# A change to a kernel

A Trainium2 kernel in raw Bass. Each change is traced through the code before it is run; then its result is given, and at the end why.

## The inputs

The reference program's inputs, by name, type and shape:

~~~text
x: float32 [32, 256, 256, 4]
cls_tok: float32 [1, 1, 256]
L0_tok_W: float32 [512, 4]
L0_tok_b: float32 [512]
L0_attn_in_w: float32 [4, 256, 1024]
L0_attn_conv_w: float32 [4, 512, 4]
L0_attn_conv_b: float32 [4, 512]
L0_attn_A_log: float32 [4, 512, 16]
L0_attn_xd_w: float32 [4, 512, 32]
L0_attn_xB_w: float32 [4, 512, 16]
L0_attn_xC_w: float32 [4, 512, 16]
L0_attn_dtp_w: float32 [4, 32, 512]
L0_attn_dtp_b: float32 [4, 512]
L0_attn_D: float32 [4, 512]
L0_attn_out_w: float32 [4, 512, 256]
L0_attn_ln_g: float32 [4, 256]
L0_attn_ln_b: float32 [4, 256]
L0_attn_merge_w: float32 [512, 256]
L0_ffn_sW1: float32 [256, 256]
L0_ffn_sb1: float32 [256]
L0_ffn_sW2: float32 [256, 128]
L0_ffn_sb2: float32 [128]
L0_ffn_sW3: float32 [128, 256]
L0_ffn_sb3: float32 [256]
L0_ffn_eW1: float32 [4, 256, 128]
L0_ffn_eb1: float32 [4, 128]
L0_ffn_eW2: float32 [4, 128, 64]
L0_ffn_eb2: float32 [4, 64]
L0_ffn_eW3: float32 [4, 64, 256]
L0_ffn_eb3: float32 [4, 256]
L0_ffn_gW: float32 [256, 4]
L0_ffn_gb: float32 [4]
L1_attn_Wq: float32 [256, 256]
L1_attn_Wk: float32 [256, 256]
L1_attn_Wv: float32 [256, 256]
L1_ffn_attention_mask: float32 [8, 1, 1, 4096]
L1_ffn_wr: float32 [256, 1]
L1_ffn_br: float32 [1]
L1_ffn_w1: float32 [256, 1024]
L1_ffn_b1: float32 [1024]
L1_ffn_w2: float32 [1024, 256]
L1_ffn_b2: float32 [256]
~~~

## The kernel

This version passes the check below. Parts that the changes do not touch are left out, as marked.

~~~python
import concourse.bass as bass
from concourse import mybir
from contextlib import ExitStack
F32 = mybir.dt.float32
ALU = mybir.AluOpType
ACT = mybir.ActivationFunctionType
AX = mybir.AxisListType
P = 128
NBATCH, S, DM = 32, 257, 256
BANK = 512
NB = 2
T = NB * S
GROUPS = NBATCH // NB
CM = DM // P
DI, NST, RNK, KW = 512, 16, 32, 4
CI = DI // P
NU = 2
PAIRS = NST // NU
UNITS = CI * PAIRS
NHB, NDA = 4, 4
AHEAD = NDA - 1
BLOCK_OF_JOB = (0, 2, 1, 3)
EPS = 1e-5
LN_SLACK = 2.0 ** -23
def mamba_phase(nc, a, h_mid, bc_dram):
    norm = ["cen0", "cen1", "var"]
    conv = ["xs0", "xs1", "cv0", "cv1", "xs2", "xs3", "cv2", "cv3"]
    gates_of_job = ["z0", "z1", "z2", "z3"]
    def preparation(jj, tokens):
        steps = norm + (["t0", "t1"] if tokens else []) + conv + ["xp", "dt0", "dt1", "dt2", "dt3"]
        return [(name, 4 if name in ("t0", "t1") else jj) for name in steps]
    def one_job(jj, more):
        keys = [("tmean", 4)] if jj == 3 and more else []
        keys += [("o0", jj - 1), ("o1", jj - 1)]
        keys += [("tvar", 4)] if jj == 3 and more else []
        keys += [("m0", 3), ("m1", 3)] if jj == 4 else []
        keys += [(name, jj) for name in gates_of_job]
        return keys + (preparation(jj + 1, jj == 2 and more) if more or jj < 3 else [])
    first_keys = [(name, 0) for name in ["t0", "t1", "tmean", "tvar"]] + preparation(0, False)
    first_keys += [(name, 0) for name in gates_of_job] + preparation(1, False)
    body_keys = [key for jj in (1, 2, 3, 4) for key in one_job(jj, True)]
    final_keys = [key for jj in (1, 2, 3) for key in one_job(jj, False)] + [("o0", 3), ("o1", 3), ("m0", 3), ("m1", 3)]
    n_first, n_body = len(first_keys), len(body_keys)
    assert n_first % 2 == 0 and n_body % 2 == 0
    slots = {key: i for i, key in enumerate(first_keys + body_keys)}
    final_slots = {key: n_first + i for i, key in enumerate(final_keys)}
    def is_final(g):
        return isinstance(g, int) and g == GROUPS - 1
    def slot(name, g, jj):
        return final_slots.get((name, jj), slots.get((name, jj))) if is_final(g) else slots[name, jj]
    def gates_at(jj):
        return 8 if jj == 4 else 5
    def norm_at(jj):
        return 12 if jj == 4 else 8
    def conv_at(jj):
        return 15 if jj in (2, 4) else 14
    norms = {("tok", 0): 0, ("job", 0): 1, ("job", 1): 2}
    for key in [("job", 2), ("job", 3), ("tok", 4), ("job", 4), ("job", 5)]:
        norms[key] = len(norms)
    def job_count(g, jj, per_job, k):
        return g * (4 * per_job) + (jj * per_job + k)
    def nth(name, g, jj):
        return g * (n_body // 2) + (slot(name, g, jj) // 2 + 1)
    def positive(count):
        return not isinstance(count, int) or count > 0
    registers = {}
    def in_registers(eng, *values):
        held = []
        for i, value in enumerate(values):
            if not isinstance(value, int):
                register = registers.get((eng.engine, i)) or eng.alloc_register(f"wait_value{i}")
                registers[eng.engine, i] = register
                eng.reg_mov(register, value)
                value = register
            held.append(value)
        return held
    with ExitStack() as ctx:
        def sb(name, shape):
            return ctx.enter_context(nc.sbuf_tensor(name, shape, F32))
        def sem(name):
            return ctx.enter_context(nc.semaphore(name))
# ... lines 82 to 122 left out
        delta = sb("delta", [P, CI, NB, S])
        u_buf = sb("u_buf", [P, 2, NB, S])
        decay = sb("decay", [P, NDA, NU, NB, S])
        hb = sb("hb", [P, NHB, NU, NB, S])
        b_all = sb("b_all", [P, PAIRS, NU, NB, S])
        c_all = sb("c_all", [P, PAIRS, NU, NB, S])
        sz = sb("sz", [P, CI, NB, S])
        y_ps = [ctx.enter_context(nc.psum_tensor(f"y_ps{i}", [P, NB, BANK], F32)) for i in range(2)]
        w_ps = [ctx.enter_context(nc.psum_tensor(f"w_ps{i}", [P, NB, BANK], F32)) for i in range(2)]
        consts_loaded = sem("consts_loaded")
        zeros_set = sem("zeros_set")
        ident_set = sem("ident_set")
        centre_set = sem("centre_set")
        setup_pe = sem("setup_pe")
        setup_act = sem("setup_act")
        in_w_loaded = sem("in_w_loaded")
        out_w_loaded = sem("out_w_loaded")
        x_loaded = [sem(f"x_loaded{i}") for i in range(2)]
        x_used = sem("x_used")
        work_full = [sem(f"work_full{i}") for i in range(2)]
        work_read = [sem(f"work_read{i}") for i in range(2)]
        h_cur_copied = sem("h_cur_copied")
        x0_ready = sem("x0_ready")
        x_b_copied = sem("x_b_copied")
        squared = sem("squared")
        rstd_ready = sem("rstd_ready")
        xhat_ready = sem("xhat_ready")
        xn_ready = sem("xn_ready")
        diag_ready = sem("diag_ready")
        bc_stored = sem("bc_stored")
        bc_loaded = [sem(f"bc_loaded{i}") for i in range(PAIRS)]
        sp_abs = sem("sp_abs")
        sp_exp = sem("sp_exp")
        sp_logs = sem("sp_logs")
        sp_sums = sem("sp_sums")
        delta_ready = sem("delta_ready")
        u_ready = sem("u_ready")
        decays_ready = sem("decays_ready")
        b_done = sem("b_done")
        scan_done = sem("scan_done")
        c_done = sem("c_done")
        skip_diag_ready = sem("skip_diag_ready")
        y_added = sem("y_added")
        yz_ready = sem("yz_ready")
        h_mid_stored = sem("h_mid_stored")
        n_const_dmas = CI + 1 + 1 + NB * CM + 4 * 7
        def on(jj, u):
            return jj + u // UNITS, u % UNITS
        def banks(name, g, jj):
            return w_ps[slot(name, g, jj) % 2]
        def full_of(name, g, jj):
            return work_full[slot(name, g, jj) % 2]
        def read_of(name, g, jj):
            return work_read[slot(name, g, jj) % 2]
        def stream(jj):
            return x_b if jj % 2 else x_f
        def run(eng, lead_in, period, tail):
            lead_in()
            period(0, 0, True, False)
            with eng.Fori(0, GROUPS - 1) as g:
                for jj in (1, 2, 3, 4):
                    period(g, jj, False, False)
            for jj in (1, 2, 3):
                period(GROUPS - 1, jj, False, jj == 3)
            tail(GROUPS - 1)
        block = ctx.enter_context(nc.Block())
        @block.sync
        def _(sp):
            def const(dst, src):
                sp.dma_start(dst, src, allow_slow_non_contiguous=True).then_inc(consts_loaded, 16)
            def load_weights(jj):
                k = BLOCK_OF_JOB[jj % 4]
                sp.dma_start(in_w[:, :, :], a["L0_attn_in_w"][k].rearrange("(c p) n -> p c n", p=P)).then_inc(in_w_loaded, 16)
                for name, lo, hi in (("xd_w", 0, RNK), ("xB_w", RNK, RNK + NST), ("xC_w", RNK + NST, RNK + 2 * NST)):
                    sp.dma_start(xp_w[:, :, lo:hi], a[f"L0_attn_{name}"][k].rearrange("(c p) n -> p c n", p=P),
                                 allow_slow_non_contiguous=True).then_inc(in_w_loaded, 16)
                sp.dma_start(dt_w[:, :], a["L0_attn_dtp_w"][k]).then_inc(in_w_loaded, 16)
            def load_out_w(jj):
                sp.dma_start(out_w[:, :, :], a["L0_attn_out_w"][BLOCK_OF_JOB[jj % 4]].rearrange("(c p) n -> p c n", p=P)
                             ).then_inc(out_w_loaded, 16)
            def bring_bc(g, jj):
                sp.wait_ge(read_of("xp", g, jj), nth("xp", g, jj))
                rows = bc_dram[jj % 2]
                sp.dma_start(rows, dtbc[RNK:, :, :].rearrange("r b s -> r (b s)")).then_inc(bc_stored, 16)
                for n in range(PAIRS):
                    counts = in_registers(sp, job_count(g, jj, 16, 16), job_count(g, jj - 1, UNITS, 3 * PAIRS + n + 1))
                    if n == 0:
                        sp.wait_ge(bc_stored, counts[0])
                    if positive(counts[1]):
                        sp.wait_ge(c_done, counts[1])
                    for dst, first_row in ((b_all, 0), (c_all, NST)):
                        r = first_row + NU * n
                        sp.dma_start(dst[:, n, :, :, :].rearrange("p n b s -> p (n b s)"),
                                     rows[r:r + NU, :].rearrange("r t -> (r t)").partition_broadcast(P)
                                     ).then_inc(bc_loaded[n], 16)
            def store_h(g):
                sp.wait_ge(read_of("m1", g, 3), nth("m1", g, 3))
                for c in range(CM):
                    sp.dma_start(h_mid[c, :, bass.ds(g * NB, NB), :], h_cur[:, c, :, :]).then_inc(h_mid_stored, 16)
            def lead_in():
# ... lines 223 to 233 left out
                    for dst, name in ((conv_b, "conv_b"), (dtp_b, "dtp_b"), (d_skip, "D"), (ln_g, "ln_g"), (ln_b, "ln_b")):
                        const(dst[:, k, :], a[f"L0_attn_{name}"][k].rearrange("(c p) -> p c", p=P))
                load_weights(0)
                bring_bc(0, 0)
            def period(g, jj, first, last):
                if not first:
                    sp.wait_ge(full_of("o1", g, jj - 1), nth("o1", g, jj - 1))
                load_out_w(jj)
                if jj == 4:
                    store_h(g)
                if not last:
                    sp.wait_ge(full_of("z3", g, jj), nth("z3", g, jj))
                    load_weights(jj + 1)
                    bring_bc(g, jj + 1)
            def tail(g):
                store_h(g)
                sp.wait_ge(h_mid_stored, GROUPS * CM * 16)
            run(sp, lead_in, period, tail)
        @block.gpsimd
        def _(pool):
            pool.memset(xs_pad[:, :, :, :], 0.0).then_inc(zeros_set, 1)
            pool.memset(decay[:, :, :, :, :], 0.0).then_inc(zeros_set, 1)
            pool.memset(mean_w[:, :], 1.0 / DM).then_inc(zeros_set, 1)
            pool.memset(tok_mean[:, :], 1.0 / DI).then_inc(zeros_set, 1)
            pool.memset(eps_t[:, :], EPS).then_inc(zeros_set, 1)
            pool.memset(sq_bias[:, :], -0.75 * 3 ** -0.5).then_inc(zeros_set, 1)
            pool.memset(ident[:, :], 0.0).then_inc(ident_set, 1)
            pool.wait_ge(ident_set, 1)
            pool.affine_select(out=ident[:, :], in_=ident[:, :], compare_op=ALU.not_equal, fill=1.0, base=0,
                               pattern=[[-1, P]], channel_multiplier=1).then_inc(ident_set, 1)
            def load_x(g, jj):
                for n in range(8):
                    c, b, half = n // 4, n // 2 % 2, n % 2
                    if positive(g * 8 + 8 * (jj // 4) + n - 1):
                        pool.wait_ge(x_used, g * 8 + 8 * (jj // 4) + n - 1)
                    src = a["x"][bass.ds(g * NB + (jj // 4 * NB + b), 1), half * P:(half + 1) * P, c * P:(c + 1) * P, :]
                    pool.dma_start(x_in[:, n % 2, :, :], src.rearrange("o i j f -> (o i) j f")).then_inc(x_loaded[n % 2], 16)
            def period(g, jj, first, last):
                if jj == 2 and not is_final(g):
                    load_x(g, 4)
            run(pool, lambda: load_x(0, 0), period, lambda g: None)
        @block.scalar
        def _(act):
            func = nc.scalar.activation
            def tokens(g, jj, c):
                act.wait_ge(full_of(f"t{c}", g, jj), nth(f"t{c}", g, jj))
                w = banks(f"t{c}", g, jj)
                func(h_next[:, c, :, 1:S], w[:, :, 1:S], ACT.Identity, bias=tok_wb[:, 4:5]).then_inc(read_of(f"t{c}", g, jj), 1)
            def copy_h(g, jj):
                act.wait_ge(read_of("t1", g, jj), nth("t1", g, jj))
                if positive((g + jj // 4) * (16 * CM)):
                    act.wait_ge(h_mid_stored, (g + jj // 4) * (16 * CM))
                func(h_cur[:, :, :, :], h_next[:, :, :, :], ACT.Identity).then_inc(h_cur_copied, 1)
            def square_tokens(g, jj):
                act.wait_ge(read_of("tmean", g, jj), nth("tmean", g, jj))
                for c in range(CM):
                    last = func(sq[:, c, :, :], cen[:, c, :, :], ACT.Square)
                last.then_inc(squared, 1)
            def centred(g, jj):
                if positive(job_count(g, jj - 1, CI, CI)):
                    act.wait_ge(delta_ready, job_count(g, jj - 1, CI, CI))
                act.wait_ge(full_of("cen0", g, jj), nth("cen0", g, jj))
                func(sq[:, 0, :, :], banks("cen0", g, jj)[:, :, 0:S], ACT.Square)
                func(cen[:, 0, :, :], banks("cen0", g, jj)[:, :, 0:S], ACT.Identity, scale=-1.0).then_inc(read_of("cen0", g, jj), 1)
                act.wait_ge(full_of("cen1", g, jj), nth("cen1", g, jj))
                func(sq[:, 1, :, :], banks("cen1", g, jj)[:, :, 0:S], ACT.Square).then_inc(squared, 1)
                func(cen[:, 1, :, :], banks("cen1", g, jj)[:, :, 0:S], ACT.Identity, scale=-1.0).then_inc(read_of("cen1", g, jj), 1)
            def inverse_deviation(kind, g, jj):
                name = "tvar" if kind == "tok" else "var"
                act.wait_ge(full_of(name, g, jj), nth(name, g, jj))
                w = banks(name, g, jj)
                func(rstd[:, :, :], w[:, :, 0:S], ACT.Ln, bias=eps_t[:, 0:1]).then_inc(read_of(name, g, jj), 1)
                act.wait_ge(read_of(name, g, jj), nth(name, g, jj))
                func(rstd[:, :, :], rstd[:, :, :], ACT.Exp, scale=-0.5).then_inc(rstd_ready, 1)
            def gain_and_bias(g, jj):
                k = BLOCK_OF_JOB[jj % 4]
                act.wait_ge(xhat_ready, job_count(g, jj, 1, 1))
                for c in range(CM):
                    last = func(xn[:, c, :, :], cen[:, c, :, :], ACT.Identity, scale=ln_g[:, k, c:c + 1],
                                bias=ln_b[:, k, c:c + 1])
                last.then_inc(xn_ready, 1)
            def start_backward(g, jj):
                act.wait_ge(x0_ready, g + jj // 4 + 1)
                if jj > 1:
                    act.wait_ge(full_of("m1", g, jj - 2), nth("m1", g, jj - 2))
                for c in range(CM):
                    last = func(x_b[:, c, :, :], x_f[:, c, :, ::-1], ACT.Identity)
                last.then_inc(x_b_copied, 1)
            def conv_input(g, jj, c):
                k = BLOCK_OF_JOB[jj % 4]
                act.wait_ge(full_of(f"xs{c}", g, jj), nth(f"xs{c}", g, jj))
                w = banks(f"xs{c}", g, jj)
                func(xs_pad[:, c % 2, :, KW - 1:], w[:, :, 0:S], ACT.Identity).then_inc(read_of(f"xs{c}", g, jj), 1)
                for tap in range(KW):
                    last = func(conv_diag[:, c % 2, tap, :], ident[:, :], ACT.Identity, scale=conv_w[:, k, c, tap:tap + 1])
                last.then_inc(diag_ready, 1)
            def conv_output(g, jj, c):
                k = BLOCK_OF_JOB[jj % 4]
                act.wait_ge(full_of(f"cv{c}", g, jj), nth(f"cv{c}", g, jj))
                w = banks(f"cv{c}", g, jj)
                if c == 0:
                    if positive(job_count(g, jj - 2, CI, CI)):
                        act.wait_ge(yz_ready, job_count(g, jj - 2, CI, CI))
                func(xc[:, jj % 2, c, :, :], w[:, :, 0:S], ACT.Silu, bias=conv_b[:, k, c:c + 1]).then_inc(read_of(f"cv{c}", g, jj), 1)
            def projections(g, jj):
                act.wait_ge(full_of("xp", g, jj), nth("xp", g, jj))
                w = banks("xp", g, jj)
                if positive(job_count(g, jj - 1, 16, 16)):
                    act.wait_ge(bc_stored, job_count(g, jj - 1, 16, 16))
                func(dtbc[:, :, :], w[0:RNK + 2 * NST, :, 0:S], ACT.Identity).then_inc(read_of("xp", g, jj), 1)
            def softplus_parts(g, jj, c):
                k = BLOCK_OF_JOB[jj % 4]
                act.wait_ge(full_of(f"dt{c}", g, jj), nth(f"dt{c}", g, jj))
                w = banks(f"dt{c}", g, jj)
                if positive(job_count(g, jj, CI, c - 1)):
                    act.wait_ge(delta_ready, job_count(g, jj, CI, c - 1))
                func(sp_e[c % 2], w[:, :, 0:S], ACT.Abs, bias=dtp_b[:, k, c:c + 1]).then_inc(sp_abs, 1)
                func(sp_r[c % 2], w[:, :, 0:S], ACT.Relu, bias=dtp_b[:, k, c:c + 1]).then_inc(read_of(f"dt{c}", g, jj), 1)
                act.wait_ge(sp_abs, job_count(g, jj, CI, c + 1))
                func(sp_e[c % 2], sp_e[c % 2], ACT.Exp, scale=-1.0).then_inc(sp_exp, 1)
                act.wait_ge(sp_exp, job_count(g, jj, CI, c + 1))
                func(sp_q[c % 2], sp_e[c % 2], ACT.Square, scale=3 ** -0.5, bias=sq_bias[:, 0:1])
            def softplus_logs(g, jj, c):
                for i in (c, c + 1):
                    func(sp_l[i % 2], sp_e[i % 2], ACT.Ln, bias=1.0).then_inc(sp_logs, 1)
            def gate(g, jj, c):
                act.wait_ge(full_of(f"z{c}", g, jj), nth(f"z{c}", g, jj))
                w = banks(f"z{c}", g, jj)
                func(sz[:, c, :, :], w[:, :, 0:S], ACT.Silu).then_inc(read_of(f"z{c}", g, jj), 1)
            def skip_weights(g, jj, c):
                jj, c = jj + c // CI, c % CI
                k = BLOCK_OF_JOB[jj % 4]
                if positive(job_count(g, jj, UNITS, PAIRS * (c - 1) + 1)):
                    act.wait_ge(y_added, job_count(g, jj, UNITS, PAIRS * (c - 1) + 1))
                func(skip_diag[:, :], ident[:, :], ACT.Identity, scale=d_skip[:, k, c:c + 1]).then_inc(skip_diag_ready, 1)
            def stream_out(g, jj, c):
                name = f"o{c}"
                act.wait_ge(full_of(name, g, jj), nth(name, g, jj))
                w = banks(name, g, jj)
                if jj % 4 == 0:
                    act.wait_ge(x_b_copied, g + jj // 4 + 1)
                dst = o_f if jj % 4 == 2 else stream(jj)
                func(dst[:, c, :, :], w[:, :, 0:S], ACT.Identity).then_inc(read_of(name, g, jj), 1)
            def decays(g, jj, u):
                jj, u = on(jj, u)
                c, n = u // PAIRS, u % PAIRS
                k = BLOCK_OF_JOB[jj % 4]
                if n == 0:
                    act.wait_ge(delta_ready, job_count(g, jj, CI, c + 1))
                if positive(job_count(g, jj, UNITS, u + 1 - NDA)):
                    act.wait_ge(scan_done, job_count(g, jj, UNITS, u + 1 - NDA))
                for i in range(NU):
                    last = func(decay[:, u % NDA, i, :, 1:S], delta[:, c, :, 1:S], ACT.Exp,
                                scale=neg_a[:, k, c, NU * n + i:NU * n + i + 1])
                last.then_inc(decays_ready, 1)
# ... lines 389 to 414 left out
            def prepare_front(g, jj):
                centred(g, jj)
                inverse_deviation("job", g, jj)
                gain_and_bias(g, jj)
            def prepare_back(g, jj):
                for c in (0, 2):
                    conv_input(g, jj, c)
                    conv_input(g, jj, c + 1)
                    conv_output(g, jj, c)
                    conv_output(g, jj, c + 1)
                projections(g, jj)
            def period(g, jj, first, last):
                for u in range(UNITS):
                    if not (last and u + AHEAD >= UNITS):
                        decays(g, jj, u + AHEAD)
                    if u % PAIRS == 5 and not (last and u > 3 * PAIRS):
                        skip_weights(g, jj, u // PAIRS + 1)
                    if u == 0:
                        softplus_parts(g, jj, 3)
                    if u == 1:
                        softplus_logs(g, jj, 2)
                    if u in (4 + (jj == 3), 5 + (jj == 3)) and not first:
                        stream_out(g, jj - 1, u - 4 - (jj == 3))
                    if jj == 3 and not last:
                        if u == 4:
                            square_tokens(g, 4)
                        if u == 6:
                            inverse_deviation("tok", g, 4)
                    if jj == 0 and u == 6 or jj == 4 and u == 8:
                        start_backward(g, jj + 1)
                    if u in (gates_at(jj) + 2, gates_at(jj) + 4):
                        c = u - gates_at(jj) - 2
                        gate(g, jj, c)
                        gate(g, jj, c + 1)
                    if jj == 4 and u == 11:
                        copy_h(g, 4)
                    if last:
                        continue
                    if u == norm_at(jj) + 1:
                        centred(g, jj + 1)
                    if u == norm_at(jj) + 2:
                        inverse_deviation("job", g, jj + 1)
                    if u == (15 if jj == 4 else 12):
                        gain_and_bias(g, jj + 1)
                    if jj == 2 and not is_final(g) and u in (13, 15):
                        tokens(g, 4, (u - 13) // 2)
                    if u in (conv_at(jj) - (conv_at(jj) == 14), conv_at(jj) + 5):
                        c = 2 if u > conv_at(jj) else 0
                        conv_input(g, jj + 1, c)
                        conv_input(g, jj + 1, c + 1)
                    if u in (conv_at(jj) + 3, conv_at(jj) + 8):
                        c = (u - conv_at(jj) - 3) // 5 * 2
                        conv_output(g, jj + 1, c)
                        conv_output(g, jj + 1, c + 1)
                    if u == conv_at(jj) + 10:
                        projections(g, jj + 1)
                    if u in (26, 27):
                        softplus_parts(g, jj + 1, u - 26)
                    if u == 27:
                        softplus_logs(g, jj + 1, 0)
                    if u == 31:
                        softplus_parts(g, jj + 1, 2)
            def tail(g):
                stream_out(g, 3, 0)
                stream_out(g, 3, 1)
            run(act, lead_in, period, tail)
        @block.vector
        def _(dve):
            def centre(g, jj):
                dve.wait_ge(full_of("tmean", g, jj), nth("tmean", g, jj))
                w = banks("tmean", g, jj)
                for c in range(CM):
                    last = dve.tensor_tensor(cen[:, c, :, :], h_next[:, c, :, :], w[:, :, 0:S], ALU.subtract)
                last.then_inc(read_of("tmean", g, jj), 1)
            def normalize(kind, g, jj):
                i = norms[kind, jj]
                dve.wait_ge(rstd_ready, g * 5 + i + 1)
                if kind == "tok" and jj:
                    dve.wait_ge(full_of("tvar", g, jj), nth("tvar", g, jj))
                dst = x_f if kind == "tok" else cen
                for c in range(CM):
                    last = dve.tensor_tensor(dst[:, c, :, :], cen[:, c, :, :], rstd[:, :, :], ALU.mult)
                last.then_inc(x0_ready if kind == "tok" else xhat_ready, 1)
            def step_size(g, jj, c, part):
                if part == 0:
                    dve.wait_ge(sp_logs, job_count(g, jj, CI, c + 1))
                    dve.scalar_tensor_tensor(out=sp_q[c % 2], in0=sp_q[c % 2], scalar=13 / 16, in1=sp_e[c % 2],
                                             op0=ALU.add, op1=ALU.mult).then_inc(sp_sums, 1)
                elif part == 1:
                    dve.wait_ge(sp_sums, job_count(g, jj, 2 * CI, 2 * c + 1))
                    dve.scalar_tensor_tensor(out=sp_l[c % 2], in0=sp_l[c % 2], scalar=LN_SLACK, in1=sp_q[c % 2],
                                             op0=ALU.add, op1=ALU.min).then_inc(sp_sums, 1)
                else:
                    dve.wait_ge(sp_sums, job_count(g, jj, 2 * CI, 2 * c + 2))
                    if positive(job_count(g, jj - 1, UNITS, PAIRS * (c + 1))):
                        dve.wait_ge(decays_ready, job_count(g, jj - 1, UNITS, PAIRS * (c + 1)))
                    dve.tensor_tensor(delta[:, c, :, :], sp_l[c % 2], sp_r[c % 2], ALU.add).then_inc(delta_ready, 1)
            def delta_x(g, jj, c):
                dve.wait_ge(delta_ready, job_count(g, jj, CI, c + 1))
                if c == 0:
                    dve.wait_ge(read_of("cv3", g, jj), nth("cv3", g, jj))
                dve.tensor_tensor(u_buf[:, c % 2, :, :], delta[:, c, :, :], xc[:, jj % 2, c, :, :], ALU.mult).then_inc(u_ready, 1)
            def b_times_u(g, jj, u):
                jj, u = on(jj, u)
                c, n = u // PAIRS, u % PAIRS
                if c == 0:
                    dve.wait_ge(bc_loaded[n], job_count(g, jj, 32, 32))
                if n == 0:
                    dve.wait_ge(u_ready, job_count(g, jj, CI, c + 1))
                if positive(job_count(g, jj, UNITS, u + 1 - NHB)):
                    dve.wait_ge(y_added, job_count(g, jj, UNITS, u + 1 - NHB))
                dve.tensor_tensor(hb[:, u % NHB, :, :, :].rearrange("p n b s -> p n (b s)"),
                                  b_all[:, n, :, :, :].rearrange("p n b s -> p n (b s)"),
                                  u_buf[:, c % 2, :, :].rearrange("p b s -> p (b s)").unsqueeze(1).to_broadcast([P, NU, T]),
                                  ALU.mult).then_inc(b_done, 1)
            def scan(g, jj, u):
                jj, u = on(jj, u)
                dve.wait_ge(decays_ready, job_count(g, jj, UNITS, u + 1))
                dve.wait_ge(b_done, job_count(g, jj, UNITS, u + 1))
                h = hb[:, u % NHB, :, :, :].rearrange("p n b s -> p (n b s)")
                dve.tensor_tensor_scan(h, decay[:, u % NDA, :, :, :].rearrange("p n b s -> p (n b s)"), h, 0.0,
                                       ALU.mult, ALU.add).then_inc(scan_done, 1)
            def c_times_h(g, jj, u):
                jj, u = on(jj, u)
                dve.wait_ge(scan_done, job_count(g, jj, UNITS, u + 1))
                h = hb[:, u % NHB, :, :, :].rearrange("p n b s -> p (n b s)")
                dve.tensor_tensor(h, h, c_all[:, u % PAIRS, :, :, :].rearrange("p n b s -> p (n b s)"),
                                  ALU.mult).then_inc(c_done, 1)
            def output(g, jj, c):
                dve.wait_ge(y_added, job_count(g, jj, UNITS, PAIRS * (c + 1)))
                dve.wait_ge(read_of(f"z{c}", g, jj), nth(f"z{c}", g, jj))
                dve.tensor_tensor(sz[:, c, :, :], y_ps[c % 2][:, :, 0:S], sz[:, c, :, :], ALU.mult).then_inc(yz_ready, 1)
            def merged(g, c):
                dve.wait_ge(full_of(f"m{c}", g, 3), nth(f"m{c}", g, 3))
                w = banks(f"m{c}", g, 3)
                if c == 0:
                    dve.wait_ge(h_cur_copied, g + 1)
                dve.tensor_tensor(h_cur[:, c, :, :], h_cur[:, c, :, :], w[:, :, 0:S], ALU.add).then_inc(read_of(f"m{c}", g, 3), 1)
            def lead_in():
                dve.wait_ge(setup_pe, 1)
                dve.wait_ge(zeros_set, 6)
                dve.wait_ge(ident_set, 2)
                dve.tensor_tensor(minus_centre[:, :], mean_w[:, :], ident[:, :], ALU.subtract).then_inc(centre_set, 1)
                centre(0, 0)
                normalize("tok", 0, 0)
                normalize("job", 0, 0)
                for c in range(2):
                    for part in range(3):
                        step_size(0, 0, c, part)
                delta_x(0, 0, 0)
                b_times_u(0, 0, 0)
            def period(g, jj, first, last):
                for u in range(UNITS):
                    size = None
                    if u in (2, 3):
                        size = g, jj, u
                    elif u in (30, 31) and not last:
                        size = g, jj + 1, u - 30
                    scan(g, jj, u)
                    if size:
                        step_size(*size, 0)
                    if u == UNITS - 1 and not last:
                        delta_x(g, jj + 1, 0)
                    if not (last and u == UNITS - 1):
                        b_times_u(g, jj, u + 1)
                    if size:
                        step_size(*size, 1)
                    c_times_h(g, jj, u)
                    if size:
                        step_size(*size, 2)
                    if u == 1 and not first:
                        output(g, jj - 1, 3)
                    if u % PAIRS == 4 and u > PAIRS:
                        output(g, jj, u // PAIRS - 1)
                    if u % PAIRS == 5 and u < 3 * PAIRS:
                        delta_x(g, jj, u // PAIRS + 1)
                    if jj == 4 and u == 8:
                        merged(g, 0)
                        merged(g, 1)
                    if last:
                        continue
                    if jj == 3 and u == 3:
                        dve.wait_ge(delta_ready, job_count(g, jj, CI, CI))
                        centre(g, 4)
                    if jj == 3 and u == 7:
                        normalize("tok", g, 4)
                    if u == (15 if jj == 4 else 12):
                        normalize("job", g, jj + 1)
            def tail(g):
                output(g, 3, 3)
                merged(g, 0)
                merged(g, 1)
            run(dve, lead_in, period, tail)
        @block.tensor
        def _(pe):
# ... lines 610 to 637 left out
            def token_mean(g, jj):
                product("tmean", g, jj, lambda b: [(mean_w[:, :], h_next[:, c, b, :]) for c in range(CM)],
                        sources=[("t0", jj), ("t1", jj)])
            def centre(g, jj):
                x = stream(jj)
                sources = ()
                if jj % 4 == 0:
                    pe.wait_ge(x0_ready, g + (jj // 4 + 1))
                elif jj % 4 == 1:
                    pe.wait_ge(x_b_copied, g + (jj // 4 + 1))
                else:
                    sources = ("o0", jj - 2), ("o1", jj - 2)
                for j in range(CM):
                    product(f"cen{j}", g, jj, lambda b: [(minus_centre[:, :] if c == j else mean_w[:, :], x[:, c, b, :])
                                                         for c in range(CM)], sources=sources)
            def variance(kind, g, jj):
                pe.wait_ge(squared, g * 5 + (norms[kind, jj] + 1))
                product("tvar" if kind == "tok" else "var", g, jj,
                        lambda b: [(mean_w[:, :], sq[:, c, b, :]) for c in range(CM)])
            def conv_in(g, jj, c):
                if c == 0:
                    pe.wait_ge(xn_ready, job_count(g, jj, 1, 1))
                    pe.wait_ge(in_w_loaded, job_count(g, jj, 5 * 16, 5 * 16))
                product(f"xs{c}", g, jj, lambda b: [(in_w[:, m, c * P:(c + 1) * P], xn[:, m, b, :]) for m in range(CM)])
            def conv(g, jj, c, part=range(NB)):
                pe.wait_ge(diag_ready, job_count(g, jj, CI, c + 1))
                product(f"cv{c}", g, jj,
                        lambda b: [(conv_diag[:, c % 2, tap, :], xs_pad[:, c % 2, b, tap:tap + S]) for tap in range(KW)],
                        sources=[(f"xs{c}", jj)], part=part)
            def projections(g, jj, part=range(NB)):
                product("xp", g, jj, lambda b: [(xp_w[:, c, :], xc[:, jj % 2, c, b, :]) for c in range(CI)],
                        rows=RNK + 2 * NST, sources=[("cv2", jj), ("cv3", jj)], part=part)
            def step_input(g, jj, c):
                product(f"dt{c}", g, jj, lambda b: [(dt_w[:, c * P:(c + 1) * P], dtbc[0:RNK, b, :])], sources=[("xp", jj)])
            def gate(g, jj, c):
                lo = DI + c * P
                product(f"z{c}", g, jj, lambda b: [(in_w[:, m, lo:lo + P], xn[:, m, b, :]) for m in range(CM)])
            def out_projection(g, jj, j, part=range(NB)):
                if j == 0:
                    pe.wait_ge(yz_ready, job_count(g, jj, CI, CI))
                    pe.wait_ge(out_w_loaded, job_count(g, jj, 16, 16))
                product(f"o{j}", g, jj, lambda b: [(out_w[:, c, j * P:(j + 1) * P], sz[:, c, b, :]) for c in range(CI)]
                        + [(ident[:, :], stream(jj)[:, j, b, :])], part=part)
            def merge(g, j):
                cols = slice(j * P, (j + 1) * P)
                product(f"m{j}", g, 3, lambda b: [(merge_w[:, c, cols], o_f[:, c, b, :]) for c in range(CM)]
                        + [(merge_w[:, CM + c, cols], x_b[:, c, b, ::-1]) for c in range(CM)],
                        sources=[("o0", 3), ("o1", 3)])
            def add_states(g, jj, u):
                jj, u = on(jj, u)
                c, n = u // PAIRS, u % PAIRS
                if n == 0:
# ... lines 690 to 692 left out
                    for b in range(NB):
                        pe.matmul(y_ps[c % 2][:, b, 0:S], skip_diag[:, :], xc[:, jj % 2, c, b, :], start=True, stop=False)
                pe.wait_ge(c_done, job_count(g, jj, UNITS, u + 1))
                for i in range(NU):
                    for b in range(NB):
                        last = pe.matmul(y_ps[c % 2][:, b, 0:S], ident[:, :], hb[:, u % NHB, i, b, :],
                                         start=False, stop=(n == PAIRS - 1 and i == NU - 1))
                last.then_inc(y_added, 1)
            def lead_in():
                pe.wait_ge(consts_loaded, 16 * n_const_dmas)
# ... lines 703 to 722 left out
                for c in range(CI):
                    step_input(0, 0, c)
            def period(g, jj, first, last):
                for u in range(UNITS):
                    if not (first and u == 0):
                        add_states(g, jj, u - 1)
                    if jj == 3 and not last and u == 1:
                        token_mean(g, 4)
                    if not first:
                        if u == 2:
                            out_projection(g, jj - 1, 0)
                        if u in (3 + (jj == 3), 4 + (jj == 3)):
                            out_projection(g, jj - 1, 1, part=[u - 3 - (jj == 3)])
                    if jj == 3 and not last and u == 5:
                        variance("tok", g, 4)
                    if jj == 4 and u in (6, 7):
                        merge(g, u - 6)
                    if gates_at(jj) <= u < gates_at(jj) + CI:
                        gate(g, jj, u - gates_at(jj))
                    if last:
                        continue
                    if u == norm_at(jj):
                        centre(g, jj + 1)
                    if u == norm_at(jj) + 2:
                        variance("job", g, jj + 1)
                    if jj == 2 and not is_final(g) and 11 <= u < 15:
                        tokens(g, 4, (u - 11) // 2, (u - 11) % 2)
                    step = u - conv_at(jj)
                    if conv_at(jj) == 14 and step < 4:
                        step += 1
                        if step in (3, 4):
                            conv(g, jj + 1, 1, part=[step - 3])
                    elif step == 3:
                        conv(g, jj + 1, 1)
                    elif step in (4, 5):
                        conv_in(g, jj + 1, step - 2)
                    elif step in (6, 7):
                        conv(g, jj + 1, 2, part=[step - 6])
                    elif step == 8:
                        conv(g, jj + 1, 3)
                    if step == 0:
                        conv_in(g, jj + 1, 0)
                        conv_in(g, jj + 1, 1)
                    elif step in (1, 2):
                        conv(g, jj + 1, 0, part=[step - 1])
                    if step in (9, 10):
                        projections(g, jj + 1, part=[step - 9])
                    if u in (26, 27, 30, 31):
                        step_input(g, jj + 1, (26, 27, 30, 31).index(u))
            def tail(g):
                add_states(g, 3, UNITS - 1)
                out_projection(g, 3, 0)
                out_projection(g, 3, 1)
                merge(g, 0)
                merge(g, 1)
            run(pe, lead_in, period, tail)
QT = 86
TILES = [(0, 86), (86, 86), (172, 85)]
GATE_TILES = (0, 128, 129)
NE, EH2 = 4, 64
HID = 1024
HC = HID // P
KEPT = 127
def tail_phase(nc, a, h_mid, out):
# ... lines 787 to 790 left out
    LAG = {"F": 0, "F'": 1, "A": 1, "R": 2}
# ... lines 792 to 796 left out
    def nth(s, name, g):
        return g * len(names[s]) + (names[s].index(name) + 1)
    def positive(count):
        return not isinstance(count, int) or count > 0
    with ExitStack() as ctx:
        def sb(name, shape):
            return ctx.enter_context(nc.sbuf_tensor(name, shape, F32))
        def sem(name):
            return ctx.enter_context(nc.semaphore(name))
# ... lines 806 to 810 left out
        before = sb("before", [QT, 3, S])
# ... lines 812 to 869 left out
        ps = {"F": ctx.enter_context(nc.psum_tensor("ps_F", [P, 2, BANK], F32)),
              "R": ctx.enter_context(nc.psum_tensor("ps_R", [P, 2, BANK], F32)),
              "A": ctx.enter_context(nc.psum_tensor("ps_A", [P, 4, BANK], F32))}
# ... lines 873 to 897 left out
        ROUTER = 15
        def run(eng, body, setup, finish):
            setup()
            for turn in (0, 1, 2):
                body(turn)
            with eng.Fori(3, GROUPS) as turn:
                body(turn)
            for turn in (GROUPS, GROUPS + 1):
                body(turn)
            finish()
        def walk(turn, slot):
            for s, name, lag in order:
                if isinstance(turn, int) and not 0 <= turn - lag < GROUPS:
                    continue
                slot(s, name, turn - lag)
# ... lines 913 to 915 left out
        def _(sp):
            def load(dst, src):
                sp.dma_start(dst, src, allow_slow_non_contiguous=True).then_inc(loaded, 16)
            def load_h(g):
                if positive(nth("F", "out_1", g - 1)):
                    sp.wait_ge(read["F"], nth("F", "out_1", g - 1))
                sp.dma_start(h["F"][:, :, :, :], h_mid[:, :, bass.ds(g * NB, NB), :].rearrange("c p b s -> p c b s")
                             ).then_inc(h_loaded, 16)
            def setup():
                load(s_w1[:, :, :], a["L0_ffn_sW1"].rearrange(chunks, p=P))
                load(s_w2[:, :, :], a["L0_ffn_sW2"].rearrange(chunks, p=P))
                load(s_w3[:, :], a["L0_ffn_sW3"])
                for e in range(NE):
                    load(e_w1[:, :, e, :], a["L0_ffn_eW1"][e].rearrange(chunks, p=P))
                    load(e_w2[:, e, :], a["L0_ffn_eW2"][e])
                load(e_w3[:, :, :], a["L0_ffn_eW3"].rearrange("(q e) k n -> (e k) q n", e=2))
                load(g_w[:, :, :], a["L0_ffn_gW"].rearrange(chunks, p=P))
                load(g_b[:, :], a["L0_ffn_gb"].partition_broadcast(P))
                load(e_b1[:, :], a["L0_ffn_eb1"].rearrange("e p -> p e"))
                load(e_b2[:, :], a["L0_ffn_eb2"].rearrange("(q e) k -> (e k) q", e=2))
                load(e_b3[:, :], a["L0_ffn_eb3"])
                load(s_b1[:, :], a["L0_ffn_sb1"].rearrange("(c p) -> p c", p=P))
                load(s_b2[:, :], a["L0_ffn_sb2"].rearrange("(c p) -> p c", p=P))
                load(s_b3[:, :], a["L0_ffn_sb3"].rearrange("(c p) -> p c", p=P))
            def body(turn):
                def slot(s, name, g):
                    if s == "R" and name in ("out_0", "out_1"):
                        b = int(name[-1])
                        sp.wait_ge(read[s], nth(s, name, g))
                        for i, (t0, n) in enumerate(TILES):
                            sp.dma_start(out[bass.ds(g * NB + b, 1), t0:t0 + n, :].rearrange("o s d -> (o s) d"),
                                         o_sb[0:n, b, i, :]).then_inc(stored[b], 16)
                    if (s, name) == ("F", "mean"):
                        load_h(g)
                walk(turn, slot)
            def finish():
                for b in range(NB):
                    sp.wait_ge(stored[b], GROUPS * 3 * 16)
            run(sp, body, setup, finish)
        @block.gpsimd
        def _(pool):
            pool.memset(ident[:, :], 0.0).then_inc(ident_set, 1)
            pool.memset(earlier[:, :, :], 1.0).then_inc(ident_set, 1)
            pool.memset(before[:, :, :], 1.0).then_inc(ident_set, 1)
            pool.memset(pair_rows[:, :, :, :], 0.0).then_inc(ident_set, 1)
            pool.memset(mean_w[:, :], 1.0 / DM).then_inc(consts_set, 1)
            pool.memset(ones[:, :], 1.0).then_inc(consts_set, 1)
            pool.memset(eps_t[:, :], EPS).then_inc(consts_set, 1)
            pool.wait_ge(ident_set, 4)
            pool.affine_select(out=ident[:, :], in_=ident[:, :], compare_op=ALU.not_equal, fill=1.0, base=0,
                               pattern=[[-1, P]], channel_multiplier=1).then_inc(consts_set, 1)
            pool.affine_select(out=earlier[:, :, :], in_=earlier[:, :, :], compare_op=ALU.is_gt, fill=0.0, base=0,
                               pattern=[[1, NE], [-1, NE]], channel_multiplier=0).then_inc(consts_set, 1)
            pool.affine_select(out=before[:, :, :], in_=before[:, :, :], compare_op=ALU.is_gt, fill=0.0, base=0,
                               pattern=[[-QT, 3], [1, S]], channel_multiplier=-1).then_inc(consts_set, 1)
            pool.affine_select(out=pair_rows[:, :, :, :], in_=pair_rows[:, :, :, :], compare_op=ALU.not_equal, fill=1.0,
                               base=0, pattern=[[-2, 2], [-1, 2], [0, EH2]], channel_multiplier=1).then_inc(consts_set, 1)
            def slot(s, name, g):
                if (s, name) == ("F", "mean"):
                    pool.wait_ge(h_loaded, g * 16 + 16)
                    pool.tensor_tensor(rstd[s][:, :, :], h[s][:, 0, :, :], h[s][:, 1, :, :], ALU.add).then_inc(h_summed[s], 1)
            run(pool, lambda turn: walk(turn, slot), lambda: None, lambda: None)
        @block.scalar
        def _(act):
            func = nc.scalar.activation
            def load(dst, src):
                act.dma_start(dst, src, allow_slow_non_contiguous=True).then_inc(loaded, 16)
# ... lines 983 to 1076 left out
        def _(dve):
            def norm(s, g):
                dve.wait_ge(rstd_ready[s], g + 1)
                for c in range(CM):
                    last = dve.tensor_tensor(x[s][:, c, :, :], x[s][:, c, :, :], rstd[s][:, :, :], ALU.mult)
                last.then_inc(x_ready[s], 1)
            def sum_stream(s):
                dve.tensor_tensor(rstd[s][:, :, :], h[s][:, 0, :, :], h[s][:, 1, :, :], ALU.add).then_inc(h_summed[s], 1)
            def spread(t, n):
                return t[:, :].unsqueeze(2).to_broadcast([P, 6, n])
            def route_logits(g):
                dve.wait_ge(full["F"], nth("F", "logits", g))
                w = ps["F"]
                dve.tensor_tensor(lg[:, :, :], w[:, 0, 0:6 * NE].rearrange("p (t e) -> p t e", e=NE),
                                  g_b[:, :].unsqueeze(1).to_broadcast([P, 6, NE]), ALU.add).then_inc(read["F"], 1)
                dve.wait_ge(read["F"], nth("F", "logits", g))
                dve.tensor_reduce(g1[:, :], lg[:, :, :], AX.X, ALU.max).then_inc(router, 1)
                dve.wait_ge(router, g * ROUTER + 1)
                dve.tensor_tensor(lg[:, :, :], lg[:, :, :], spread(g1, NE), ALU.subtract).then_inc(router, 1)
            def route_ranks(g):
# ... lines 1097 to 1100 left out
                dve.wait_ge(router, g * ROUTER + 4)
                dve.tensor_tensor(gp[:, :, :], lg[:, :, :], spread(g2, NE), ALU.mult).then_inc(router, 1)
                dve.wait_ge(router, g * ROUTER + 5)
                each, other = (gp[:, :, :].unsqueeze(d).to_broadcast([P, 6, NE, NE]) for d in (3, 2))
# ... lines 1105 to 1109 left out
                dve.tensor_tensor(flat, flat, earlier[:, :, :].rearrange("p e j -> p (e j)").unsqueeze(1)
                                  .to_broadcast([P, 6, NE * NE]), ALU.mult).then_inc(router, 1)
                dve.tensor_tensor(gate[:, :, :], gp[:, :, :], spread(g1, NE), ALU.subtract).then_inc(router, 1)
                dve.wait_ge(router, g * ROUTER + 10)
# ... lines 1114 to 1117 left out
            def route_gates(g):
                dve.wait_ge(router_exp, g * 2 + 2)
                dve.scalar_tensor_tensor(out=gate[:, :, :], in0=rank[:, :, :], scalar=2.0, in1=gate[:, :, :],
                                         op0=ALU.is_lt, op1=ALU.mult).then_inc(router, 1)
                dve.wait_ge(router, g * ROUTER + 13)
                dve.tensor_reduce(g1[:, :], gate[:, :, :], AX.X, ALU.add).then_inc(router, 1)
                dve.wait_ge(router, g * ROUTER + 14)
                dve.reciprocal(g2[:, :], g1[:, :]).then_inc(router, 1)
                dve.wait_ge(router, g * ROUTER + 15)
                dve.tensor_tensor(gate[:, :, :], gate[:, :, :], spread(g2, NE), ALU.mult).then_inc(gates_ready, 1)
            def slot(s, name, g):
                kind, _, i = name.partition("_")
# ... lines 1130 to 1151 left out
                elif (s, kind) == ("F", "gates") and i != "t":
                    dve.wait_ge(full[s], nth(s, name, g))
                    w = ps[s]
                    dve.tensor_tensor(e2[:, int(i), :, :], e2[:, int(i), :, :], w[:, 0:NB, 0:S], ALU.mult).then_inc(read[s], 1)
                elif (s, kind) == ("F", "out"):
                    c = int(i)
# ... lines 1158 to 1207 left out
                elif (s, name) == ("R", "rank"):
                    dve.wait_ge(full[s], nth(s, name, g))
                    w = ps[s]
                    dve.scalar_tensor_tensor(out=sel_w[:, :, :], in0=w[:, 0:NB, 0:S], scalar=float(KEPT), in1=w_rows[:, :, :],
                                             op0=ALU.is_lt, op1=ALU.mult).then_inc(read[s], 1)
                elif (s, kind) == ("R", "y"):
                    c = int(i)
                    dve.wait_ge(full[s], nth(s, name, g))
                    w = ps[s]
                    dve.scalar_tensor_tensor(out=sq["R"][:, c, :, :], in0=w[:, 0:NB, 0:S], scalar=b_2[:, c:c + 1],
                                             in1=sel_w[:, :, :], op0=ALU.add, op1=ALU.mult).then_inc(read[s], 1)
                    dve.wait_ge(read[s], nth(s, name, g))
                    dve.tensor_tensor(xh[:, c, :, :], xh[:, c, :, :], sq["R"][:, c, :, :], ALU.add).then_inc(o_ready, 1)
            run(dve, lambda turn: walk(turn, slot), lambda: dve.wait_ge(loaded, 16 * n_loads), lambda: None)
        @block.tensor
        def _(pe):
            def setup():
                pe.wait_ge(loaded, 16 * n_loads)
                pe.wait_ge(consts_set, 7)
                for c in range(CM):
                    rows = slice(c * P, (c + 1) * P)
                    for e in range(CM):
                        pe.matmul(ps["A"][:, c, 0:DM], w_k[:, e, rows], w_q[:, e, :], start=(e == 0), stop=(e == CM - 1))
                    for e in range(CM):
                        last = pe.matmul(ps["A"][:, CM + c, e * P:(e + 1) * P], w_v[:, e, rows], ident[:, :], start=True, stop=True)
                last.then_inc(setup_full, 1)
                pe.wait_ge(setup_read, 1)
# ... lines 1235 to 1240 left out
                def product(terms, rows=slice(0, P)):
                    for b in range(NB):
                        for k, (lhs, rhs) in enumerate(terms(b)):
                            last = pe.matmul(w[rows, b, 0:S], lhs, rhs, start=(k == 0), stop=(k == len(terms(b)) - 1))
                    return last
# ... lines 1246 to 1345 left out
INPUTS = ['x', 'cls_tok', 'L0_tok_W', 'L0_tok_b'] + ['L0_attn_' + n for n in (
# ... lines 1347 to 1349 left out
def kernel(**inputs):
# ... lines 1351 to 1356 left out
    for name in INPUTS:
        v = _np.ascontiguousarray(inputs[name])
        arrays["in_" + name] = v
        a[name] = nc.dram_tensor("in_" + name, v.shape, _mybir.dt.from_np(v.dtype), kind="ExternalInput").ap()
    out = nc.dram_tensor("out_0", (NBATCH, S, DM), F32, kind="ExternalOutput").ap()
    h_mid = nc.dram_tensor("h_mid", (CM, P, NBATCH, S), F32, kind="Internal").ap()
    bc_dram = nc.dram_tensor("bc_dram", (2, 2 * NST, T), F32, kind="Internal").ap()
# ... lines 1364 to 1368 left out
~~~

## The check

Each version is built for the chip and then run in the instruction-level simulator with its race detector on. The run must end, and the outputs must be finite and agree with the reference within bounds. A version can fail by a data race, a semaphore race, a deadlock, NaN or inf, wrong values, a read of memory that it has not written, or a refusal by the build. The simulator fills memory that was never written with NaN and refuses most reads of bytes that still belong to an earlier tile.

## Change 1, to the kernel above

~~~diff
--- before.py
+++ after.py
@@ -18,6 +18,7 @@
 PAIRS = NST // NU
 UNITS = CI * PAIRS
 NHB, NDA = 4, 4
+POOL_PAIRS = (3, 7)
 AHEAD = NDA - 1
 BLOCK_OF_JOB = (0, 2, 1, 3)
 EPS = 1e-5
@@ -159,6 +160,7 @@
         u_ready = sem("u_ready")
         decays_ready = sem("decays_ready")
         b_done = sem("b_done")
+        pool_b_done = sem("pool_b_done")
         scan_done = sem("scan_done")
         c_done = sem("c_done")
         skip_diag_ready = sem("skip_diag_ready")
@@ -261,17 +263,34 @@
             pool.wait_ge(ident_set, 1)
             pool.affine_select(out=ident[:, :], in_=ident[:, :], compare_op=ALU.not_equal, fill=1.0, base=0,
                                pattern=[[-1, P]], channel_multiplier=1).then_inc(ident_set, 1)
-            def load_x(g, jj):
-                for n in range(8):
+            def load_x(g, jj, tiles):
+                for n in tiles:
                     c, b, half = n // 4, n // 2 % 2, n % 2
                     if positive(g * 8 + 8 * (jj // 4) + n - 1):
                         pool.wait_ge(x_used, g * 8 + 8 * (jj // 4) + n - 1)
                     src = a["x"][bass.ds(g * NB + (jj // 4 * NB + b), 1), half * P:(half + 1) * P, c * P:(c + 1) * P, :]
                     pool.dma_start(x_in[:, n % 2, :, :], src.rearrange("o i j f -> (o i) j f")).then_inc(x_loaded[n % 2], 16)
+            def b_times_u(g, jj, u):
+                c, n = u // PAIRS, u % PAIRS
+                if c == 0:
+                    pool.wait_ge(bc_loaded[n], in_registers(pool, job_count(g, jj, 32, 32))[0])
+                pool.wait_ge(u_ready, job_count(g, jj, CI, c + 1))
+                if positive(job_count(g, jj, UNITS, u + 1 - NHB)):
+                    pool.wait_ge(y_added, job_count(g, jj, UNITS, u + 1 - NHB))
+                pool.tensor_tensor(hb[:, u % NHB, :, :, :].rearrange("p n b s -> p n (b s)"),
+                                   b_all[:, n, :, :, :].rearrange("p n b s -> p n (b s)"),
+                                   u_buf[:, c % 2, :, :].rearrange("p b s -> p (b s)").unsqueeze(1).to_broadcast([P, NU, T]),
+                                   ALU.mult).then_inc(pool_b_done, 1)
             def period(g, jj, first, last):
-                if jj == 2 and not is_final(g):
-                    load_x(g, 4)
-            run(pool, lambda: load_x(0, 0), period, lambda g: None)
+                more = jj == 2 and not is_final(g)
+                if more:
+                    load_x(g, 4, (0, 1))
+                for u in range(UNITS):
+                    if u % PAIRS in POOL_PAIRS:
+                        b_times_u(g, jj, u)
+                    if more and u == 11:
+                        load_x(g, 4, range(2, 8))
+            run(pool, lambda: load_x(0, 0, range(8)), period, lambda g: None)
         @block.scalar
         def _(act):
             func = nc.scalar.activation
@@ -517,6 +536,8 @@
             def b_times_u(g, jj, u):
                 jj, u = on(jj, u)
                 c, n = u // PAIRS, u % PAIRS
+                if n in POOL_PAIRS:
+                    return
                 if c == 0:
                     dve.wait_ge(bc_loaded[n], job_count(g, jj, 32, 32))
                 if n == 0:
@@ -530,7 +551,12 @@
             def scan(g, jj, u):
                 jj, u = on(jj, u)
                 dve.wait_ge(decays_ready, job_count(g, jj, UNITS, u + 1))
-                dve.wait_ge(b_done, job_count(g, jj, UNITS, u + 1))
+                n = u % PAIRS
+                taken = len([v for v in range(u + 1) if v % PAIRS in POOL_PAIRS])
+                if n in POOL_PAIRS:
+                    dve.wait_ge(pool_b_done, job_count(g, jj, CI * len(POOL_PAIRS), taken))
+                else:
+                    dve.wait_ge(b_done, job_count(g, jj, UNITS - CI * len(POOL_PAIRS), u + 1 - taken))
                 h = hb[:, u % NHB, :, :, :].rearrange("p n b s -> p (n b s)")
                 dve.tensor_tensor_scan(h, decay[:, u % NDA, :, :, :].rearrange("p n b s -> p (n b s)"), h, 0.0,
                                        ALU.mult, ALU.add).then_inc(scan_done, 1)
~~~

### Trace

1. The diff, hunk by hunk.
 - Adds the constant `POOL_PAIRS = (3, 7)`.
 - Adds one semaphore, `pool_b_done`.
 - `load_x` takes `tiles`. Pool gets a `b_times_u` that reads `b_all` and `u_buf`, writes `hb`, and waits on `bc_loaded`, `u_ready`, `y_added`. Pool's `period` runs it at u%8 in (3, 7) and splits the x load into tiles 0–1 and 2–7.
 - DVE `b_times_u` returns early for those n, dropping its `bc_loaded` and `y_added` waits there.
 - DVE `scan` waits on `pool_b_done` or on a rescaled `b_done`.

2. Counts. One job has units 3, 7, 11, 15, 19, 23, 27, 31 on Pool, so 8, and 24 on DVE.
 - `job_count(g, jj, CI * len(POOL_PAIRS), taken)` is g*32 + jj*8 + taken. Job 0, u=3: taken=1, wait 1. u=31: taken=8, wait 8. Job 1, u=3: wait 9.
 - `b_done`: u=0 waits 1 (the lead-in product), u=2 waits 3, u=4 waits 5-1=4, u=30 waits 31-7=24. Job 1, u=0 waits 25, posted at u=31 of job 0 through `on(jj, 32)`.
 - Last job, g=15, jj=3: `pool_b_done` ends at 480+24+8=512, which is 64 jobs times 8.
 Both counters agree with their increments, and each has one incrementing engine.

3. Slot reuse in `hb`. Units 3, 7, 11... all have u%4 = 3, so Pool always writes slot 3. Is the old unit finished? Pool waits `y_added` >= u-3, which covers unit u-4. At u=7 this is 4, so PE has read unit 3's slot; at job 1, u=3 it is 32, unit 31 of job 0. PE's matmuls followed `c_done`, so DVE's in-place write is also before. For g=0, jj=0, u=3 the value is 0 and `positive` skips it; the slot has no earlier user. In the other direction, scan(u) waits on Pool's increment, and the Trainium skill says a GPSIMD write completes when its data has landed. Closed both ways.

4. `u_buf` reuse. DVE used to be its only reader; now Pool reads it too. Can `delta_x` overwrite half 0 while Pool still reads it? `delta_x(c=2)` runs at u=13 and overwrites c=0, whose last Pool reader is unit 7. DVE passed scan(7), and so `pool_b_done` >= 2, six units earlier. c=3 at u=21 overwrites c=1, last read by unit 15. The next job's c=0 comes at u=31, after scan(23); its c=1 at u=5, after the earlier scan(31). DVE's own last readers, such as unit 6, are covered by `b_done` in the same way. The read of fresh data is covered by Pool's `u_ready` >= c+1.

5. `b_all` and `c_all`. DVE no longer waits on `bc_loaded[3]` or `[7]`, yet `c_times_h` reads `c_all[:, 3]`. Who orders that against the DMA? Pool at c=0 waits `bc_loaded[n]` >= 32 per job, which is both DMAs (16 each); its product then posts `pool_b_done`, DVE's scan waits for that, and `c_times_h` waits for scan. The chain holds at u=3 and u=7, and later c values reuse the same rows.
 For the next overwrite, SP waits `c_done` for unit 24+n. For n=3 that is unit 27, whose `c_times_h` follows scan(27), which follows Pool's read. Increments of the next job also cannot satisfy the present wait early, since those DMAs are issued only after it has passed.

6. The split x load: does Pool block on PE while PE needs Pool? At jj=2, tiles 0 and 1 wait `x_used` >= g*8+7 and g*8+8, the previous group's tiles, consumed earlier by the naming of `tokens`. After unit 11, tiles 2..7 wait for g*8+9 to g*8+14. The body of PE `tokens` is left out; its calls at u=11..14, one per (c, b), fit two tiles each. Tile 7 then needs six tiles used, reached at PE u=13.
 PE at u=13 needs `add_states(12)`, so `c_done` for unit 12. DVE units 12, 13 and 14 use `b_done`; only scan(15) needs Pool again. Bank t1 is two slots after `var`, which ACT reads at its u=10. ACT at u=12 issues `decays(15)`, needing `scan_done` for unit 11 only. No cycle appears; Pool resumes for unit 15 once PE has done u=13.

7. Would the whole load placed first have mattered? The first two tiles are enough for PE's u=11, and Pool unit 11 precedes the remaining tiles. Unit 11 needs `y_added` >= 8 and `u_ready` for c=1, produced at DVE u=5. Both come earlier than PE's `tokens`.

8. Other cycles. Pool unit u needs units up to u-4 added; DVE reaches scan(u) after scan(u-1) and `c_times_h(u-1)`, none of which needs Pool beyond unit u-4. PE `add_states(u-4)` is not behind anything needing unit u. At lead-in, `load_x(0, 0, range(8))` waits at most for six used tiles, from PE's lead-in, which precedes unit 0.

9. Trip structure. `run` gives Pool period(0,0), the Fori with jj=1..4, then jj=1..3 with g=15: the same 64 jobs as DVE. `more` is false on the final pass since `is_final` holds there.

10. Legality. The operands are fp32 SBUF views `[P, NU, T]`, one a step-0 broadcast; no PSUM is involved. The Trainium skill says two-input elementwise work runs on GPSIMD, more slowly, and that its cores are not mutually ordered between instructions. Each core here works on its own partitions, and the reused slot is ordered by `y_added`, so that warning does not bite. `in_registers` keys by engine, so Pool gets its own register, rewritten before each wait in program order. One more semaphore keeps the total below the 256 on the core, of which some are reserved. SBUF is unchanged.

11. Weighing. The riskiest new access is Pool's read of `u_buf` against DVE's later `delta_x`; `dve.wait_ge(pool_b_done, ...)` in `scan` closes it. The dropped `bc_loaded` waits are closed through the same semaphore. The remaining doubt is the left-out `tokens` body and the builder's treatment of registers on Pool. A pass is forecast.

Verdict before the run: it passes the check (chance of passing: 87 in 100).

### Result

The version passed the check. It also gave the right result on a Trainium2 chip.

## Why change 1 passed

A near version deadlocked:

~~~text
DeadlockException: Deadlock detected!
simulate(): machine quiescent with 43 timeline(s) still parked — deadlock:
  core 0 I-11812: parked on SemWait { wait: SyncWait { sync_type: semaphore, id: 110, ant_name: Some("x_used"), wait_mode: sem_ge_reg, wait_value: None, wait_reg: Some("Pool_tmp_689") }, receive_overhead_ns: 8 }
  core 0 I-1651: parked on SemWait { wait: SyncWait { sync_type: semaphore, id: 141, ant_name: Some("scan_done"), wait_mode: sem_ge_reg, wait_value: None, wait_reg: Some("Activation_tmp_1648") }, receive_overhead_ns: 8 }
[cut]
~~~

From that version to this one:

~~~diff
--- before.py
+++ after.py
@@ -264,6 +264,6 @@
             pool.affine_select(out=ident[:, :], in_=ident[:, :], compare_op=ALU.not_equal, fill=1.0, base=0,
                                pattern=[[-1, P]], channel_multiplier=1).then_inc(ident_set, 1)
-            def load_x(g, jj):
-                for n in range(8):
+            def load_x(g, jj, tiles):
+                for n in tiles:
                     c, b, half = n // 4, n // 2 % 2, n % 2
                     if positive(g * 8 + 8 * (jj // 4) + n - 1):
@@ -283,10 +283,13 @@
                                    ALU.mult).then_inc(pool_b_done, 1)
             def period(g, jj, first, last):
-                if jj == 2 and not is_final(g):
-                    load_x(g, 4)
+                more = jj == 2 and not is_final(g)
+                if more:
+                    load_x(g, 4, (0, 1))
                 for u in range(UNITS):
                     if u % PAIRS in POOL_PAIRS:
                         b_times_u(g, jj, u)
-            run(pool, lambda: load_x(0, 0), period, lambda g: None)
+                    if more and u == 11:
+                        load_x(g, 4, range(2, 8))
+            run(pool, lambda: load_x(0, 0, range(8)), period, lambda g: None)
         @block.scalar
         def _(act):
~~~

The riskiest place is Pool's order in the period with `jj == 2`. `load_x(g, 4, ...)` makes tile n wait for `x_used` >= g*8+8+n-1. Tiles 0 and 1 need g*8+7 and g*8+8, which the previous group's tiles supply. Tile 2 needs g*8+9, one tile of the new group.

PE first calls `tokens(g, 4, ...)` at u=11, after `add_states(g, jj, 10)`. That needs `c_done`, and so the scans, of units 0 to 10, and units 3 and 7 now need Pool's `b_times_u`.

The near version issues all eight tiles before the unit loop. Pool stops at tile 2, never posts unit 3, and PE never reaches u=11. The message fits: Pool is parked on `x_used`, Activation on `scan_done`. That the tile is 2 and the unit is 3 follows from the code; the message prints neither.

Here `load_x(g, 4, (0, 1))` and `if more and u == 11` put units 3, 7 and 11 before the blocking tiles. Tile 7 needs g*8+14, reached at PE u=13 if each `tokens` call uses two tiles; DVE needs Pool again only at unit 15. In the kernel before the change, Pool had no units, so the early load blocked nothing else.

The rule comes from the code: Pool runs its waits in program order.

The trace in hindsight. The forecast was right. Step 6 decided it: the two-tile start, the waits g*8+9 to g*8+14, and Pool's return for unit 15, all of which recount. 

Step 7 asks "Would the whole load placed first have mattered?" and leaves it unanswered; the near run answers that it deadlocks. Step 11 ranks the `u_buf` read as riskiest, whereas the near run shows the x load as the delicate place; its reasons for `u_buf` do hold.

Step 6's two tiles per call and step 8's lead-in order rest on left-out lines. The result shows that neither deadlocks this version, though it does not print the tiles per call; it also settles step 11's doubts about `tokens` and the registers on Pool.

To carry over. When work that other engines wait for is added to a queue that also issues blocking loads, check for each load's wait whether its satisfaction depends on the added work placed later in that same queue.
